# A change to a kernel

A Trainium2 kernel in raw Bass. Each change is traced through the code before it is run; then its result is given, and at the end why.

## The inputs

From the reference program:

~~~python
kernel_name = 'mk_conv_preact_d2_conv_nchw384_r2_940166'
~~~

The reference program's inputs, by name, type and shape:

~~~text
x: float32 [32, 192, 56, 56]
L0_conv_weight: float32 [192, 1, 31, 31]
L0_conv_bias_term: float32 [192]
L1_conv_weight_coord: float32 [1, 4, 2]
L1_conv_radius: float32 [1, 4, 1, 1]
L1_conv_weights: float32 [1, 192, 4]
~~~

## The kernel

This version passes the check below. Parts that the changes do not touch are left out, as marked.

~~~python
from contextlib import ExitStack
import concourse.bass as bass
from concourse import mybir
ALU = mybir.AluOpType
ACT = mybir.ActivationFunctionType
AX_X = mybir.AxisListType.X
F32 = mybir.dt.float32
F32R = mybir.dt.float32r
P = 128
B, C, H, W = 32, 192, 56, 56
GROUPS = 32
CG = C // GROUPS
BANDS = 4
HB = 16
HB_LAST = H - (BANDS - 1) * HB
RUN = HB * W
HALF = RUN // 2
HALVES = H * W // HALF
M = 2 * H
JW = W // 2
N = JW * B
BANK = 512
JH = JW // 2
WP = W + 4
JE = JH + 1
N_D = JE * B
JQ = JH // 2
JZ = JQ + 1
N_HALVED = 3 * JZ
N_OP = {1: (2 * JE + N_HALVED) * B, 2: 3 * N_D}
AT_EVEN = 0
AT_D = JE + 1
AT_D2 = AT_D + 2 * JE
AT_MEMBERS = AT_D2 + 2 * JZ
AT_ODD = AT_MEMBERS + JZ + 1
N_T = AT_ODD + JE + 1
CP = 96
CT = C // CP
K1, K2 = 31, 11
POINTS = 4
EPS = 1e-5
X_RING = 4
P_RING = 2
T_RING = 2
I_RING = 1
AHEAD = 2
FIRST, SECOND = 1, 2
F_PLACES = 2
PLACES = [0, N_OP[1], 2 * N_OP[1]]
N_PLACES = 2 * N_OP[1] + N_OP[2]
PATTERN = [x for c in range(CG) for x in ((FIRST, c), (SECOND, (c - 2) % CG))]
SLOTS = len(PATTERN)
FIRST_SLOTS = [s for s in range(SLOTS) if PATTERN[s][0] == FIRST]
SECOND_SLOTS = [s for s in range(SLOTS) if PATTERN[s][0] == SECOND]
LATE_SLOTS = [s for s in SECOND_SLOTS if PATTERN[s][1] >= CG - 2]
NORM_STEPS = 15
class Filter:
    def __init__(self, K, first_pair):
        self.K = K
        self.pad = K // 2
# ... lines 61 to 69 left out
        self.L = self.D + self.sums
        self.cell = 4
        self.slab = H * self.cell
        self.block = self.L * self.slab
        self.windows = []
        for q in range(BANDS):
            first, last = HB * q, min(H, HB * q + HB) - 1
            self.windows.append((max(0, first - self.pad), min(H - 1, last + self.pad) + 1))
        self.margin = HB - 1
        self.period = (K + self.margin) * self.cell
        self.padded = self.L * self.period + self.margin * self.cell
    def taps(self, parity_in, parity_out):
        rest = parity_in - parity_out + self.offset + self.pad
        column = rest % 2
        return column, (column - rest) // 2 - self.d0, len(range(column, self.K, 2))
    def products(self):
# ... lines 86 to 93 left out
        pairs_of_taps = range(self.halved)
        return [
            (0, 0, 2 * JE + 2 * JZ, -1, JZ, JQ, [(n, first_halved + n) for n in pairs_of_taps]),
            (3, 0, 2 * JE, -1, JZ, JQ, [(n, first_sum + 2 * n) for n in pairs_of_taps]),
            (3, JQ, 2 * JE + JZ, -1, JZ, JQ, [(n, first_sum + 2 * n + 1) for n in pairs_of_taps]),
            (1, 0, 0, -3, JE, JH, [(m, 2 * m) for m in taps]),
            (2, 0, JE, -3, JE, JH, [(m, 2 * m + 1) for m in taps]),
        ]
def slots(i):
    if not isinstance(i, int) or 2 <= i < GROUPS:
        return list(range(SLOTS))
    return [s for s in range(SLOTS) if 0 <= channel(i, s)[1] < GROUPS]
def channel(i, s):
    conv, c = PATTERN[s]
    return conv, (i if conv == FIRST else i - 2 if s in LATE_SLOTS else i - 1), c
def job(i, s):
    if isinstance(i, int) and not 2 <= i < GROUPS:
        return sum(len(slots(k)) for k in range(i)) + slots(i).index(s)
    return i * SLOTS + (s + CG - 2 - SLOTS)
def ring(i, s, size):
    return job(i if isinstance(i, int) else 2, s) % size
def first_ordinal(i, s):
    return i * CG + PATTERN[s][1]
LAST_SHORT = 8
def place(i, s):
    if isinstance(i, int) and i >= GROUPS:
        return PLACES[(job(i, s) - (GROUPS * SLOTS - LAST_SHORT)) % 3]
    return PLACES[PATTERN[s][1] % F_PLACES] if PATTERN[s][0] == FIRST else PLACES[F_PLACES]
def place_free(i, s):
    if isinstance(i, int) and i >= GROUPS:
        return job(i, s) - 2
    conv, n = PATTERN[s][0], job(i, s)
    if conv == FIRST:
        if isinstance(i, int) and i < 2:
            firsts = [(a, b) for a in range(2) for b in slots(a) if PATTERN[b][0] == FIRST]
            at = firsts.index((i, s)) - F_PLACES
            return job(*firsts[at]) + 1 if at >= 0 else 0
        return n - 3
    return n - 1
def later(i, s, k):
    here = slots(i)
    at = here.index(s) + k
    while at >= len(here):
        at -= len(here)
        i = i + 1
        here = slots(i)
        if not here:
            return None
    return i, here[at]
def earlier(i, s):
    here = slots(i)
    if s != here[0]:
        return i, here[here.index(s) - 1]
    if isinstance(i, int) and i == 0:
        return None
    return i - 1, slots(i - 1)[-1]
MEASURED = {0: [0, 1], 1: [2], 4: [3], 6: [4, 5]}
MEASURED_SECOND_GROUP = {6: [0, 1, 2], 8: [3, 4, 5]}
NORM1_SLOT = 8
LAST_FIRST = FIRST_SLOTS[-1]
def on_gpsimd(i):
    return not isinstance(i, int) or i >= 2
def norm2_group(i, s):
    if not isinstance(i, int):
        return i - 1 if s == 2 else None
    if i == 1:
        return 0 if s == 0 else None
    if i == GROUPS - 1 and s == SLOTS - 1:
        return i
    return i - 1 if 2 <= i < GROUPS and s == 2 else None
def norm_ordinal(conv, g):
    if conv == FIRST:
        return 0 if isinstance(g, int) and g == 0 else g * 2 - 1
    return norm2_ordinal(g)
def norm2_ordinal(i):
    return 2 * GROUPS - 1 if isinstance(i, int) and i == GROUPS - 1 else i * 2 + 2
def positive(value):
    return not isinstance(value, int) or value > 0
def conv_norm_kernel(nc, x, weight1, bias, coord, radius, weight2, out):
    f1, f2 = Filter(K1, -1), Filter(K2, 0)
    with ExitStack() as ctx:
        def sb(name, shape, dt=F32):
            return ctx.enter_context(nc.sbuf_tensor(name, shape, dt))
        def sem(name):
            return ctx.enter_context(nc.semaphore(name))
        raw = sb("raw", [P, X_RING, CG * RUN])
        images = sb("images", [P, I_RING, HB * WP])
        xt = sb("xt", [P, N_T * B])
        x_hi = sb("x_hi", [P, N_PLACES], F32R)
        x_lo = sb("x_lo", [P, N_PLACES], F32R)
        yt = sb("yt", [P, N])
        p2 = yt[:, 0:JH * B]
        gathered = yt[0:B, JH * B:JH * B + HALVES * CG * 6]
        toep1 = sb("toep1", [P, T_RING, f1.block], F32R)
        toep2 = sb("toep2", [P, T_RING, f2.block], F32R)
        bias_all = sb("bias_all", [P, C])
        part1 = sb("part1", [P, 2, CG, 6])
        part2 = sb("part2", [P, 2, CG, 6])
        norm1 = sb("norm1", [P, 2])
        norm2 = sb("norm2", [P, 2])
        small = sb("small", [B, 8])
        wait_carrier = sb("wait_carrier", [1, 1])
        w2_src = sb("w2_src", [CP, CT, POINTS])
        coord_all = sb("coord_all", [CP, POINTS * 2])
        radius_all = sb("radius_all", [CP, POINTS])
        radius_inverse = sb("radius_inverse", [CP, POINTS])
        acc = ctx.enter_context(nc.psum_tensor("acc", [P, P_RING, 4, BANK], F32))
        padded1 = nc.dram_tensor("padded1", [C, 2, f1.padded], F32)
        padded2 = nc.dram_tensor("padded2", [C, 2, f2.padded], F32)
        x0_landed = [sem(f"x0_landed{k}") for k in range(CG // 2)]
        x_landed = sem("x_landed")
        w_landed = sem("w_landed")
        w_later_landed = sem("w_later_landed")
        bias_landed = sem("bias_landed")
        params_landed = sem("params_landed")
        toep1_landed = [sem(f"toep1_landed{k}") for k in range(T_RING)]
        toep2_landed = [sem(f"toep2_landed{k}") for k in range(T_RING)]
        bufs_zeroed = sem("bufs_zeroed")
        area2_zeroed = sem("area2_zeroed")
        area1_zeroed = sem("area1_zeroed")
        sums_ready = sem("sums_ready")
        untapped_cleared = sem("untapped_cleared")
        acc_zeroed = sem("acc_zeroed")
        last_band_zeroed = sem("last_band_zeroed")
        toep_zeroed = sem("toep_zeroed")
        taps_chain = sem("taps_chain")
        radius_inverted = sem("radius_inverted")
        taps_laid = sem("taps_laid")
        w_hi_ready = sem("w_hi_ready")
        w_lo_ready = sem("w_lo_ready")
        padded_stored = sem("padded_stored")
        parts1_ready = sem("parts1_ready")
        parts2_ready = sem("parts2_ready")
        norm_chain = sem("norm_chain")
        var_ready = sem("var_ready")
        std_ready = sem("std_ready")
        xn_ready = sem("xn_ready")
        xt_ready = sem("xt_ready")
        xd_inner_ready = sem("xd_inner_ready")
        xd_ready = sem("xd_ready")
        hi_inner_ready = sem("hi_inner_ready")
        hi_ready = sem("hi_ready")
        lo_inner_ready = sem("lo_inner_ready")
        lo_ready = sem("lo_ready")
        p2_done = sem("p2_done")
        conv_done = sem("conv_done")
        u_done = sem("u_done")
        p2_copied = sem("p2_copied")
# ... lines 242 to 248 left out
        spare = raw[0:CP, 1:X_RING, :].rearrange("p g n -> p (g n)")
        W1_FIRST = 2 * f1.padded
        AREAS = [[0, f1.padded],
                 [W1_FIRST + K1 * K1 + k * f2.padded for k in range(4)],
                 [2 * CG * RUN, 2 * CG * RUN]]
        WORK_START = [W1_FIRST + K1 * K1, AREAS[1][3] + f2.padded, CG * RUN]
        WORKS = [2, 2, 1]
        w1_first = spare[:, W1_FIRST:W1_FIRST + K1 * K1]
        def piece(start, size):
            return spare[:, start:start + size]
        w1_later = piece(CG * RUN + f1.K * 2 * (f1.D + f1.sums), K1 * K1)
        assert CG * RUN + f1.K * 2 * (f1.D + f1.sums) + K1 * K1 <= 2 * CG * RUN
        assert AREAS[2][0] + f1.padded <= (X_RING - 1) * CG * RUN
        TEMPS = WORK_START[0] + 2 * f1.K * 2 * (f1.D + f1.sums)
        lin = piece(TEMPS, 2 * K2).rearrange("p (a k) -> p a k", a=2)
# ... lines 264 to 272 left out
        STAGES = [[(f1, 0, 0), (f1, 0, 1)],
                  [(f2, 0, 0), (f2, 0, 1), (f2, 1, 0), (f2, 1, 1)],
                  [(f1, 1, 0), (f1, 1, 1)]]
        BEFORE = [0, 2, 6, 8]
        def sums_done(k, u):
            units = [f for stage in STAGES for f, _, _ in stage][:BEFORE[k] + u + 1]
            return sum(f.sum_steps for f in units)
        def scratch(k, u):
            f = STAGES[k][0][0]
            return WORK_START[k] + (u % WORKS[k]) * (f.K * 2 * (f.D + f.sums))
        def work(k, u):
            f = STAGES[k][0][0]
            start = scratch(k, u)
            assert start + f.K * 2 * (f.D + f.sums) <= (X_RING - 1) * CG * RUN
            return spare[:, start:start + f.K * 2 * f.D].rearrange("p (k o d) -> p k o d", o=2, d=f.D)
        def work_sums(k, u):
            f = STAGES[k][0][0]
            start = scratch(k, u) + f.K * 2 * f.D
            return spare[:, start:start + f.K * 2 * f.sums].rearrange("p (k o d) -> p k o d", o=2, d=f.sums)
        def add_halved(k, u, engine):
            f = STAGES[k][u][0]
            sums = work_sums(k, u)
            return engine.tensor_tensor(sums[:, :, :, f.D // 2:], sums[:, :, :, 0:f.D // 2:2],
                                        sums[:, :, :, 1:f.D // 2:2], ALU.add)
        def padded(k, u):
            f = STAGES[k][0][0]
            return spare[:, AREAS[k][u]:AREAS[k][u] + f.padded]
        def padded_rows(k, u, part):
            f = STAGES[k][0][0]
            rows = padded(k, u)[:, 0:f.L * f.period].rearrange("p (m r o e) -> p e r o m", m=f.L, o=2, e=2)
            return rows[:, part, f.margin:f.margin + f.K, :, :]
        def margins(k, u):
            f = STAGES[k][0][0]
            rows = padded(k, u)[:, 0:f.L * f.period].rearrange("p (m n) -> p m n", m=f.L)
            return rows[:, :, 0:f.margin * f.cell], padded(k, u)[:, f.L * f.period:]
        def untapped(k, u):
            f, _, e = STAGES[k][u]
            places = []
            for o in range(2):
                _, first, count = f.taps(e, o)
                places += [work(k, u)[:, :, o, d:d + 1] for d in range(f.D) if not first <= d < first + count]
            return places
        BUFS_ZEROED = 3 + 2 * I_RING + sum(len(margins(0, u)) + len(untapped(0, u)) for u in range(len(STAGES[0])))
        def pairs(tile):
            return tile.rearrange("p (j b) -> p j b", b=B)
        def image(k):
            return images[:, k, :].rearrange("p (h w) -> p h w", w=WP)
        def xt_view(start, dims):
            return bass.AP(xt, start * B, [[N_T * B, P]] + dims)
        def transposed():
            return xt_view(AT_ODD, [[B, JE], [(AT_EVEN + 1 - AT_ODD) * B, 2], [1, B]])
        def shifted_even():
            return xt_view(AT_EVEN, [[B, 2], [1, N_D]])
        def repeated_odd():
            return xt_view(AT_ODD, [[0, 2], [1, N_D]])
        def differences_held():
            return xt_view(AT_D, [[N_D, 2], [1, N_D]])
        def differences_of_halves():
            members, evens = [2 * B, JZ], [1, B]
            return (xt_view(AT_D2, [[JZ * B, 2], [1, JZ * B]]),
                    xt_view(AT_ODD - 1, [[2 * B, 2], members, evens]), xt_view(AT_ODD, [[0, 2], members, evens]))
        def members():
            return xt[:, AT_MEMBERS * B:(AT_MEMBERS + JZ) * B], xt_view(AT_ODD, [[2 * B, JZ], [1, B]])
        def inner_operand(i, s, tile):
            if PATTERN[s][0] == FIRST:
                start, size, at = AT_D2, N_HALVED * B, place(i, s) + 2 * N_D
            else:
                start, size, at = AT_EVEN + 1, N_D, place(i, s)
            return xt[:, start * B:start * B + size], tile[:, at:at + size]
        def outer_operand(i, s, tile):
            at = place(i, s) + (0 if PATTERN[s][0] == FIRST else N_D)
            return xt[:, AT_D * B:AT_D * B + 2 * N_D], tile[:, at:at + 2 * N_D]
        def sums_view(i, s):
            return acc[:, ring(i, s, P_RING), 3, 0:JH * B].rearrange("p (s i b) -> p s i b", s=2, b=B)
        def p2_common():
            return bass.AP(yt, B, [[N, P], [0, 2], [2 * B, JQ], [1, B]])
        def p2_odd():
            return bass.AP(yt, B, [[N, P], [2 * B, JQ], [1, B]])
        def p2_by_parity():
            return bass.AP(yt, 0, [[N, P], [B, 2], [2 * B, JQ], [1, B]])
        def outer(i, s):
            return acc[:, ring(i, s, P_RING), 1:3, 0:JH * B]
        def raw_rows(g, c):
            return raw_channel(g, c).rearrange("p (h w) -> p h w", w=W)
        def raw_channel(g, c):
            return raw[:, g % X_RING, c * RUN:(c + 1) * RUN]
        def band_rows(q):
            return HB if q < BANDS - 1 else HB_LAST
        def raw_band(g, q, c0, c1):
            return raw[B * q:B * q + B, g % X_RING, c0 * RUN:c1 * RUN].rearrange(
                "p (c n) -> p c n", n=RUN)[:, :, 0:band_rows(q) * W]
        def dram_band(images, g, q, c0, c1):
            return images[:, g, c0:c1, q * RUN:q * RUN + band_rows(q) * W]
        def blocks(tile):
            return tile.rearrange("p h (j e) -> p j h e", e=2)
        block = ctx.enter_context(nc.Block())
        @block.sync
        def _(sp):
            def load_x(g):
                for q in range(BANDS):
                    sp.dma_start(raw_band(g, q, 0, CG), dram_band(x_dram, g, q, 0, CG)).then_inc(x_landed, 16)
            def load_toeplitz(m, place, f, padded, toep, landed):
                for q in range(BANDS):
                    (lo, hi), rows = f.windows[q], band_rows(q)
                    first = HB - rows
                    for e in range(2):
                        src = bass.AP(padded, m * (2 * f.padded) + e * f.padded + (lo - HB * q + f.pad + first) * f.cell,
                                      [[f.cell, rows], [f.period, f.L], [1, (hi - lo) * f.cell]])
                        slabs = toep[2 * (HB * q + first) + e:2 * HB * (q + 1):2, place, :].rearrange(
                            "p (k n) -> p k n", n=f.slab)
                        sp.dma_start(slabs[:, :, lo * f.cell:hi * f.cell].bitcast(F32), src).then_inc(landed[place], 16)
            def load_toeplitz1(m, place):
                load_toeplitz(m, place, f1, padded1, toep1, toep1_landed)
            def load_toeplitz2(m, place):
                load_toeplitz(m, place, f2, padded2, toep2, toep2_landed)
            def store(g, c0, c1):
                for q in range(BANDS):
                    sp.dma_start(dram_band(out_dram, g, q, c0, c1), raw_band(g, q, c0, c1)).then_inc(out_stored, 16)
            for c in range(0, CG, 2):
                for q in range(BANDS):
                    sp.dma_start(raw_band(0, q, c, c + 2), dram_band(x_dram, 0, q, c, c + 2)).then_inc(x0_landed[c // 2], 16)
            sp.dma_start(bias_all[:], bias.rearrange("(o c) -> o c", o=1).to_broadcast([P, C])).then_inc(bias_landed, 16)
            issued = [0]
            def store_filters(k, first=0, last=CP, units=None):
                units = units or range(len(STAGES[k]))
                sp.wait_ge(w_lo_ready, 2 * (BEFORE[k] + units[-1] + 1))
                for u in units:
                    f, t, e = STAGES[k][u]
                    target = padded1 if f is f1 else padded2
                    sp.dma_start(target[t * CP + first:t * CP + last, e, :], padded(k, u)[first:last, :]
                                 ).then_inc(padded_stored, 16)
                    issued[0] += 1
            def filters_stored():
                sp.wait_ge(padded_stored, 16 * issued[0])
            store_filters(0, 0, CG)
            filters_stored()
            sp.wait_ge(toep_zeroed, 1)
            for m in range(T_RING):
                load_toeplitz1(m, m)
            store_filters(0, CG, CP // 2)
            def filters_and_first_loads(k):
                if k == 1:
                    store_filters(0, CP // 2, CP)
                if k == 2:
                    filters_stored()
                    load_x(1)
                    sp.dma_start(w1_later, weight1[CP:2 * CP].rearrange("p o h w -> p (o h w)")).then_inc(w_later_landed, 16)
                if k == 3:
                    store_filters(1)
                if k == 4:
                    filters_stored()
                    sp.wait_ge(toep_zeroed, 2)
                    for m in range(T_RING):
                        load_toeplitz2(m, m)
                if k == 5:
                    store_filters(2, units=[0])
                if k == 8:
                    sp.wait_ge(w_lo_ready, 2 * BEFORE[3])
                    sp.wait_ge(x_landed, 16 * BANDS)
                    load_x(2)
                    store_filters(2, 0, CP // 2, units=[1])
                if k == 9:
                    store_filters(2, CP // 2, CP, units=[1])
            def next_toeplitz(i, s):
                conv, g, c = channel(i, s)
                m = g * CG + (c + T_RING)
                if not isinstance(m, int) or m < C:
                    (load_toeplitz1 if conv == FIRST else load_toeplitz2)(m, c % T_RING)
            def iteration(i):
                for s in slots(i):
                    n = job(i, s)
                    if positive(n):
                        sp.wait_ge(conv_done, n)
                        next_toeplitz(*earlier(i, s))
                    if isinstance(i, int) and i < 2:
                        filters_and_first_loads(n)
                    if s == 5 and not (isinstance(i, int) and i < 2):
                        sp.wait_ge(residual_added, job(i, 3) + 1)
                        store(i - 2, CG // 2, CG)
                    if s == 7 and not (isinstance(i, int) and (i == 0 or i + 2 >= GROUPS)):
                        if positive(i - 1):
                            sp.wait_ge(out_stored, (i - 1) * (16 * BANDS * 2))
                        sp.wait_ge(x_landed, (i + 1) * (16 * BANDS))
                        if isinstance(i, int) and i == 1:
                            filters_stored()
                        load_x(i + 2)
                    if s == SLOTS - 1:
                        sp.wait_ge(residual_added, job(i, 9) + 1)
                        store(i - 1, 0, CG // 2)
            iteration(0)
            iteration(1)
            with sp.Fori(2, GROUPS - 2) as i:
                iteration(i)
            for k in range(GROUPS - 2, GROUPS + 2):
                iteration(k)
            for c in range(CG // 2, CG):
                sp.wait_ge(residual_added, SLOTS * GROUPS - (CG - 1 - c))
                store(GROUPS - 1, c, c + 1)
            sp.wait_ge(out_stored, 16 * BANDS * (2 * GROUPS + CG // 2 - 1))
        @block.gpsimd
        def _(pool):
            def zero_last_band(g0, g1):
                missing = raw[B * (BANDS - 1):P, g0:g1].rearrange("p g (c n) -> p (g c) n", n=RUN)[:, :, HALF:RUN]
                nc.gpsimd.memset(missing, 0.0).then_inc(last_band_zeroed, 1)
            steps = [0]
            def step(ins):
                steps[0] += 1
                ins.then_inc(taps_chain, 1)
                pool.wait_ge(taps_chain, steps[0])
            def taps_11x11():
                for k in range(K2):
                    at = -1.0 + 2.0 * k / (K2 - 1)
                    nc.gpsimd.memset(lin[:, 0, k:k + 1], at)
                    step(nc.gpsimd.memset(lin[:, 1, K2 - 1 - k:K2 - k], at))
                pool.wait_ge(radius_inverted, 1)
                for p in range(POINTS):
                    for axis in range(2):
                        step(nc.gpsimd.tensor_scalar(dist_raw[:, axis, :], lin[:, axis, :],
                                                     coord_all[:, 2 * p + axis:2 * p + axis + 1], None, ALU.subtract))
                    step(nc.gpsimd.tensor_scalar(dist_part[:], dist_raw[:], 0.0, 2.0, ALU.max, ALU.mult))
                    step(nc.gpsimd.tensor_tensor(dist[:], dist_part[:], dist_raw[:], ALU.subtract))
# ... lines 494 to 528 left out
            def clear(k, zeroed):
                cleared = [x for u in range(len(set(AREAS[k]))) for x in margins(k, u)]
                cleared += [x for u in range(WORKS[k]) for x in untapped(k, u)]
                for x in cleared[:-1]:
                    nc.gpsimd.memset(x, 0.0)
                nc.gpsimd.memset(cleared[-1], 0.0).then_inc(zeroed, 1)
                pool.wait_ge(zeroed, 1)
            nc.gpsimd.memset(toep1[:].bitcast(F32), 0.0).then_inc(toep_zeroed, 1)
            pool.wait_ge(toep_zeroed, 1)
            zero_last_band(0, 1)
# ... lines 539 to 550 left out
            def differences(i, s):
                n = job(i, s)
                pool.wait_ge(xt_ready, n + 1)
                if PATTERN[s][0] == FIRST:
                    nc.gpsimd.tensor_tensor(*differences_of_halves(), ALU.subtract)
                    nc.gpsimd.tensor_copy(*members()).then_inc(xd_inner_ready, 1)
                    nc.gpsimd.tensor_tensor(differences_held(), shifted_even(), repeated_odd(), ALU.subtract
                                            ).then_inc(xd_ready, 1)
                else:
                    nc.gpsimd.tensor_tensor(differences_held(), repeated_odd(), shifted_even(), ALU.subtract
                                            ).then_inc(xd_ready, 1)
            def iteration(i):
                for s in slots(i):
                    differences(i, s)
# ... lines 565 to 569 left out
        def _(act):
            def normalise(i, s):
                n = job(i, s)
                conv, g, c = channel(i, s)
                norm = norm1 if conv == FIRST else norm2
                if c == 0:
                    act.wait_ge(norm_chain, (norm_ordinal(conv, g) + 1) * NORM_STEPS)
                if positive(n + 1 - I_RING):
                    act.wait_ge(xt_ready, n + 1 - I_RING)
                nc.scalar.activation(image(ring(i, s, I_RING))[:, :, 1:1 + W], raw_rows(g, c), ACT.Identity,
                                     bias=norm[:, 0:1], scale=norm[:, 1:2]).then_inc(xn_ready, 1)
            def high(i, s):
                n = job(i, s)
                if PATTERN[s][0] == FIRST:
                    act.wait_ge(xd_inner_ready, first_ordinal(i, s) + 1)
                else:
                    act.wait_ge(xt_ready, n + 1)
                free = place_free(i, s)
                if positive(free):
                    act.wait_ge(conv_done, free)
                source, high_part = inner_operand(i, s, x_hi)
                nc.scalar.activation(high_part, source, ACT.Copy).then_inc(hi_inner_ready, 1)
                act.wait_ge(xd_ready, n + 1)
                source, high_part = outer_operand(i, s, x_hi)
                nc.scalar.activation(high_part, source, ACT.Copy).then_inc(hi_ready, 1)
            def copy_p2(i, s):
                n = job(i, s)
                conv, g, c = channel(i, s)
                act.wait_ge(p2_done, n + 1)
                if positive(n):
                    act.wait_ge(residual_added, n)
                if conv == FIRST:
                    nc.scalar.activation(p2_odd(), pairs(acc[:, ring(i, s, P_RING), 0, 0:JQ * B]), ACT.Identity, bias=bias_all[:, bass.ds(g * CG + c, 1)]
                                         ).then_inc(p2_copied, 1)
                else:
                    nc.scalar.activation(p2, acc[:, ring(i, s, P_RING), 0, 0:JH * B], ACT.Copy).then_inc(p2_copied, 1)
            def root(f):
                act.wait_ge(var_ready, f + 1)
                nc.scalar.activation(small[:, 5:6], small[:, 4:5], ACT.Sqrt).then_inc(std_ready, 1)
            def lay_taps(k, u):
                f, t, e = STAGES[k][u]
                if u >= WORKS[k]:
                    act.wait_ge(w_lo_ready, 2 * (BEFORE[k] + u - WORKS[k] + 1))
                source = (taps2[:, t, :] if f is f2 else w1_later if t else w1_first)
                taps = source.rearrange("p (h w) -> p h w", w=f.K)
                for o in range(2):
                    column, first, count = f.taps(e, o)
                    nc.scalar.activation(work(k, u)[:, :, o, first:first + count],
                                         taps[:, ::-1, column:column + 2 * count - 1:2], ACT.Copy).then_inc(taps_laid, 1)
            def high_taps(k, u):
                f, done = STAGES[k][u][0], BEFORE[k] + u
                act.wait_ge(taps_laid, 2 * (done + 1))
                if WORKS[k] == 1 and u == 1:
                    act.wait_ge(untapped_cleared, len(untapped(k, 1)))
                    act.wait_ge(padded_stored, 16 * 11)
                nc.scalar.activation(padded_rows(k, u, 0).bitcast(F32R)[:, :, :, 0:f.D], work(k, u), ACT.Copy
                                     ).then_inc(w_hi_ready, 1)
            def high_sums(k, u):
                f, done = STAGES[k][u][0], BEFORE[k] + u
                act.wait_ge(sums_ready, sums_done(k, u))
                nc.scalar.activation(padded_rows(k, u, 0).bitcast(F32R)[:, :, :, f.D:f.L], work_sums(k, u), ACT.Copy
                                     ).then_inc(w_hi_ready, 1)
            act.dma_start(w1_first, weight1[0:CP].rearrange("p o h w -> p (o h w)")).then_inc(w_landed, 16)
            act.dma_start(w2_src[:], weight2.rearrange("o (t p) n -> p t (o n)", p=CP)).then_inc(params_landed, 16)
            act.dma_start(coord_all[:], coord.rearrange("o n e -> o (n e)").to_broadcast([CP, POINTS * 2])).then_inc(params_landed, 16)
            act.dma_start(radius_all[:], radius.rearrange("o n a b -> o (n a b)").to_broadcast([CP, POINTS])).then_inc(params_landed, 16)
            act.wait_ge(w_landed, 16)
            act.wait_ge(bufs_zeroed, BUFS_ZEROED)
            lay_taps(0, 0)
            lay_taps(0, 1)
# ... lines 640 to 643 left out
            root(0)
            act.wait_ge(last_band_zeroed, 1)
            for s in slots(0)[:AHEAD]:
                normalise(0, s)
                high(0, s)
            normalise(*later(0, 0, AHEAD))
            act.wait_ge(bias_landed, 16)
            def filter_share(n):
                if n == 1:
                    act.wait_ge(area2_zeroed, 1)
                    for u in range(2):
                        lay_taps(1, u)
                    for u in range(2):
                        high_taps(1, u)
                        high_sums(1, u)
                if n == 2:
                    for u in range(2, 4):
                        lay_taps(1, u)
                    for u in range(2, 4):
                        high_taps(1, u)
                        high_sums(1, u)
                if n == 4:
                    act.wait_ge(area1_zeroed, 1)
                    act.wait_ge(w_later_landed, 16)
                    lay_taps(2, 0)
                    high_taps(2, 0)
                    high_sums(2, 0)
                if n == 5:
                    lay_taps(2, 1)
                if n == 6:
                    high_taps(2, 1)
                    high_sums(2, 1)
            def iteration(i):
                peeled = isinstance(i, int)
                for s in slots(i):
                    after, then = later(i, s, AHEAD), later(i, s, AHEAD + 1)
                    group2 = norm2_group(i, s)
                    copy_first = PATTERN[s][0] == SECOND or on_gpsimd(i)
                    if copy_first:
                        copy_p2(i, s)
                    if after and not on_gpsimd(i):
                        high(*after)
                    if s == NORM1_SLOT and not (peeled and (i == 0 or i >= GROUPS - 1)):
                        root(i * 2 + 1)
                    if group2 is not None and PATTERN[s][0] == FIRST:
                        root(norm2_ordinal(group2))
                    if after and on_gpsimd(i):
                        high(*after)
                    if group2 is not None and PATTERN[s][0] == SECOND:
                        root(norm2_ordinal(group2))
                    if not copy_first:
                        copy_p2(i, s)
                    if peeled and i == 0 and job(i, s) == CG - 1 - AHEAD:
                        root(1)
                    if then:
                        normalise(*then)
                    if peeled and i < 2:
                        filter_share(job(i, s))
            iteration(0)
            iteration(1)
            with act.Fori(2, GROUPS - 1) as i:
                iteration(i)
            for k in range(GROUPS - 1, GROUPS + 2):
                iteration(k)
        @block.vector
        def _(dve):
            done = [0]
            def link(ins):
                done[0] += 1
                ins.then_inc(norm_chain, 1)
            def normalisation_begins(f, g, parts, parts_ready, added):
                done[0] = 0
                def settle():
                    dve.wait_ge(norm_chain, f * NORM_STEPS + done[0])
                dve.wait_ge(parts_ready, (g + 1) * (2 * CG))
                nc.vector.memset(small[:, 1:2], 0.0)
                if positive(added):
                    dve.wait_ge(residual_added, added)
                for q in range(BANDS):
                    held = min(2, HALVES - 2 * q)
                    link(nc.vector.tensor_copy(gathered[:, q * 2 * CG * 6:(q * 2 + held) * CG * 6],
# ... lines 725 to 728 left out
                dve.wait_ge(norm_chain, f * NORM_STEPS + done[0])
                nc.vector.tensor_scalar(small[:, 4:5], small[:, 3:4], EPS, None, ALU.add).then_inc(var_ready, 1)
            def normalisation_ends(f, norm, normalised=None):
                def settle():
                    dve.wait_ge(norm_chain, f * NORM_STEPS + done[0])
# ... lines 734 to 751 left out
                assert done[0] == NORM_STEPS
            def normalisation(f, g, parts, parts_ready, norm, added, normalised=None):
                normalisation_begins(f, g, parts, parts_ready, added)
                normalisation_ends(f, norm, normalised)
            def statistics(parts, parts_ready, g, c, halves=(0, 1)):
                for k in halves:
                    held = P if k == 0 else B * (BANDS - 1)
                    nc.vector.bn_stats(parts[0:held, k, c, :], raw_channel(g, c)[0:held, k * HALF:(k + 1) * HALF]
                                       ).then_inc(parts_ready, 1)
            def transpose_in(i, s):
                n = job(i, s)
                dve.wait_ge(xn_ready, n + 1)
                if positive(n):
                    dve.wait_ge(lo_ready, n)
                nc.vector.transpose(transposed(), blocks(image(ring(i, s, I_RING)))[:, :, ::-1, :]).then_inc(xt_ready, 1)
            def differences(i, s):
                n = job(i, s)
                dve.wait_ge(xt_ready, n + 1)
                if PATTERN[s][0] == FIRST:
                    nc.vector.tensor_tensor(*differences_of_halves(), ALU.subtract)
                    nc.vector.tensor_copy(*members()).then_inc(xd_inner_ready, 1)
                    nc.vector.tensor_tensor(differences_held(), shifted_even(), repeated_odd(), ALU.subtract
                                            ).then_inc(xd_ready, 1)
                else:
                    nc.vector.tensor_tensor(differences_held(), repeated_odd(), shifted_even(), ALU.subtract
                                            ).then_inc(xd_ready, 1)
            def low_inner(i, s):
                dve.wait_ge(hi_inner_ready, job(i, s) + 1)
                (source, low_part), (_, high_part) = inner_operand(i, s, x_lo), inner_operand(i, s, x_hi)
                nc.vector.tensor_tensor(low_part, source, high_part.bitcast(F32), ALU.subtract).then_inc(lo_inner_ready, 1)
            def low(i, s):
                dve.wait_ge(hi_ready, job(i, s) + 1)
                (source, low_part), (_, high_part) = outer_operand(i, s, x_lo), outer_operand(i, s, x_hi)
                nc.vector.tensor_tensor(low_part, source, high_part.bitcast(F32), ALU.subtract).then_inc(lo_ready, 1)
            def combine(i, s):
                f = first_ordinal(i, s)
                dve.wait_ge(p2_copied, job(i, s) + 1)
                dve.wait_ge(u_done, f + 1)
                nc.vector.tensor_tensor(p2_by_parity(), sums_view(i, s), p2_common(), ALU.add).then_inc(comb_ready, 1)
            def outputs(i, s):
                n = job(i, s)
                if PATTERN[s][0] == FIRST:
                    dve.wait_ge(comb_ready, first_ordinal(i, s) + 1)
                else:
                    dve.wait_ge(p2_copied, n + 1)
                dve.wait_ge(conv_done, n + 1)
                nc.vector.tensor_tensor(outer(i, s), outer(i, s), p2.unsqueeze(1).to_broadcast([P, 2, JH * B]),
                                        ALU.add).then_inc(y_ready, 1)
            def transpose_out(i, s):
                n = job(i, s)
                dve.wait_ge(y_ready, n + 1)
                if positive(n):
                    dve.wait_ge(residual_added, n)
                nc.vector.transpose(yt[:].rearrange("p (i s b) -> p s i b", s=2, b=B),
                                    outer(i, s).rearrange("p s (i b) -> p s i b", b=B)).then_inc(image_ready, 1)
            def add_residual(i, s):
                n = job(i, s)
                conv, g, c = channel(i, s)
                dve.wait_ge(image_ready, n + 1)
                rows = raw_rows(g, c).rearrange("p h (j e) -> p h j e", e=2)
                nc.vector.tensor_tensor(rows, yt[:].rearrange("p (j h e) -> p h j e", h=HB, e=2), rows, ALU.add
                                        ).then_inc(residual_added, 1)
            def statistics2(i, s, halves=(0, 1)):
                if halves[0] == 0:
                    dve.wait_ge(residual_added, job(i, s) + 1)
                    nc.vector.memset(wait_carrier[:], 0.0)
                conv, g, c = channel(i, s)
                statistics(part2, parts2_ready, g, c, halves)
            for u in range(len(STAGES[0])):
                for part in margins(0, u):
                    nc.vector.memset(part, 0.0).then_inc(bufs_zeroed, 1)
                for part in untapped(0, u):
                    nc.vector.memset(part, 0.0).then_inc(bufs_zeroed, 1)
            for at in (AT_EVEN, AT_ODD - 1, AT_ODD + JE):
                nc.vector.memset(xt[:, at * B:(at + 1) * B], 0.0).then_inc(bufs_zeroed, 1)
            for k in range(I_RING):
                nc.vector.memset(image(k)[:, :, 0:1], 0.0).then_inc(bufs_zeroed, 1)
                nc.vector.memset(image(k)[:, :, 1 + W:], 0.0).then_inc(bufs_zeroed, 1)
            dve.wait_ge(bufs_zeroed, BUFS_ZEROED)
            nc.vector.memset(acc[B * (BANDS - 1):P], 0.0).then_inc(acc_zeroed, 1)
            def sum_taps(u):
                dve.wait_ge(taps_laid, 2 * (u + 1))
                pair = work(0, u).rearrange("p k o (m s) -> p k o s m", s=2)
                for o in range(2):
                    nc.vector.tensor_tensor(work_sums(0, u)[:, :, o, 0:f1.D // 2], pair[:, :, o, 0, :], pair[:, :, o, 1, :],
                                            ALU.add).then_inc(sums_ready, 1)
                dve.wait_ge(sums_ready, sums_done(0, u) - 1)
                add_halved(0, u, nc.vector).then_inc(sums_ready, 1)
            def low_taps(u):
                dve.wait_ge(w_hi_ready, 2 * u + 1)
                nc.vector.tensor_tensor(padded_rows(0, u, 1).bitcast(F32R)[:, :, :, 0:f1.D], work(0, u),
                                        padded_rows(0, u, 0)[:, :, :, 0:f1.D], ALU.subtract).then_inc(w_lo_ready, 1)
            def low_sums(u):
                dve.wait_ge(w_hi_ready, 2 * u + 2)
                dve.wait_ge(sums_ready, sums_done(0, u))
                nc.vector.tensor_tensor(padded_rows(0, u, 1).bitcast(F32R)[:, :, :, f1.D:f1.L], work_sums(0, u),
                                        padded_rows(0, u, 0)[:, :, :, f1.D:f1.L], ALU.subtract).then_inc(w_lo_ready, 1)
            def first_statistics(k):
                dve.wait_ge(x0_landed[k], 16 * BANDS)
                for c in (2 * k, 2 * k + 1):
                    statistics(part1, parts1_ready, 0, c)
# ... lines 853 to 868 left out
            def iteration(i):
                peeled = isinstance(i, int)
                for s in slots(i):
# ... lines 872 to 882 left out
                    def second_normalisation():
                        if group2 is not None:
                            normalised = None if peeled and i == 1 else later(i, s, AHEAD if s == SLOTS - 1 else 1)
                            normalised = normalised and job(*normalised) + 1
                            if early2:
                                return normalised
                            else:
                                normalisation(norm2_ordinal(group2), group2, part2, parts2_ready, norm2, n, normalised)
# ... lines 891 to 896 left out
                    if conv == FIRST:
# ... lines 898 to 904 left out
                        if s in measured and s == min(measured):
                            dve.wait_ge(x_landed, (i + 1) * (16 * BANDS))
                        for c1 in measured.get(s, []):
                            statistics(part1, parts1_ready, i + 1, c1)
# ... lines 909 to 929 left out
                    else:
                        if measure_before:
                            statistics2(*before, (0,))
                        if after and not on_gpsimd(after[0]):
                            differences(*after)
                        if group2 is not None:
                            statistics2(*before, (1,))
                            normalised = job(*later(i, s, AHEAD)) + 1
# ... lines 938 to 940 left out
                            normalisation_ends(norm2_ordinal(group2), norm2, normalised)
                        for c1 in measured.get(s, []):
                            statistics(part1, parts1_ready, i + 1, c1, (0,))
                        outputs(i, s)
                        if measure_before and group2 is None:
                            statistics2(*before, (1,))
                        for c1 in measured.get(s, []):
                            statistics(part1, parts1_ready, i + 1, c1, (1,))
                        transpose_out(i, s)
                        low_first = after and not on_gpsimd(after[0])
                        if low_first:
                            low_inner(*after)
                            low(*after)
                        add_residual(i, s)
                        if after and not low_first and group2 is None:
                            low_inner(*after)
                            low(*after)
                    if peeled and i == 0 and n == CG - 1 - AHEAD:
                        dve.wait_ge(last_band_zeroed, 2)
                        dve.wait_ge(x_landed, 16 * BANDS)
                        for c1 in range(CG):
                            statistics(part1, parts1_ready, 1, c1)
                        normalisation(1, 1, part1, parts1_ready, norm1, n + 1, job(0, LAST_FIRST) + 1)
            iteration(0)
            iteration(1)
            with dve.Fori(2, GROUPS - 1) as i:
                iteration(i)
            for k in range(GROUPS - 1, GROUPS + 2):
                iteration(k)
        @block.tensor
        def _(pe):
            pe.wait_ge(acc_zeroed, 1)
            def toeplitz(toep, f, place, part, k):
                return bass.AP(toep, place * f.block + k * f.slab + part, [[T_RING * f.block, P], [2, M]])
            def convolve(i, s, f, toep, place_of_toep):
                n, at, p = job(i, s), place(i, s), ring(i, s, P_RING)
                done = [p2_done, None, u_done, None, conv_done] if f.halved else [p2_done, None, conv_done]
                before_outer = 3 if f.halved else 1
                for k, (bank, column, start, shift, held, count, matrices) in enumerate(f.products()):
                    if k == before_outer:
                        pe.wait_ge(lo_ready, n + 1)
                        if positive(n + 1 - P_RING):
                            pe.wait_ge(image_ready, n + 1 - P_RING)
                    def outputs(m):
                        return max(0, -(m + shift)), min(count, held - (m + shift))
                    matrices = sorted(matrices, key=lambda x: outputs(x[0])[0] - outputs(x[0])[1])
                    for m, w in matrices:
                        j0, j1 = outputs(m)
                        dst = acc[0:M, p, bank, (column + j0) * B:(column + j1) * B]
                        cols = slice(at + (start + j0 + m + shift) * B, at + (start + j1 + m + shift) * B)
                        for part, src in ((0, x_hi), (0, x_lo), (1, x_hi)):
                            last = nc.tensor.matmul(dst, toeplitz(toep, f, place_of_toep, part, w), src[:, cols],
                                                    start=(m == matrices[0][0] and part == 0 and src is x_hi),
                                                    stop=(m == matrices[-1][0] and part == 1), skip_group_check=True)
                    if done[k] is not None:
                        last.then_inc(done[k], 1)
            def iteration(i):
                for s in slots(i):
                    n = job(i, s)
                    pe.wait_ge(lo_inner_ready, n + 1)
                    if positive(n + 1 - P_RING):
                        pe.wait_ge(y_ready, n + 1 - P_RING)
                    conv, g, c = channel(i, s)
                    f, toep, landed = (f1, toep1, toep1_landed) if conv == FIRST else (f2, toep2, toep2_landed)
                    pe.wait_ge(landed[c % T_RING], g * (16 * 2 * BANDS * CG // T_RING) + 16 * 2 * BANDS * (c // T_RING + 1))
                    convolve(i, s, f, toep, c % T_RING)
            iteration(0)
            iteration(1)
            with pe.Fori(2, GROUPS) as i:
                iteration(i)
            iteration(GROUPS)
            iteration(GROUPS + 1)
_INS = ["x", "L0_conv_weight", "L0_conv_bias_term", "L1_conv_weight_coord", "L1_conv_radius", "L1_conv_weights"]
def kernel(**inputs):
    import numpy as _np
    import concourse.bacc as _bacc
    from concourse.bass_utils import run_bass_kernel_spmd as _run
    nc = _bacc.Bacc("TRN2", target_bir_lowering=False, num_devices=1)
    arrays, args = {}, []
    for name in _INS:
        a = _np.ascontiguousarray(inputs[name])
        arrays[f"in_{name}_dram"] = a
        args.append(nc.dram_tensor(f"in_{name}_dram", a.shape, mybir.dt.from_np(a.dtype), kind="ExternalInput").ap())
    out = nc.dram_tensor("out_0_dram", (B, C, H, W), F32, kind="ExternalOutput").ap()
    conv_norm_kernel(nc, *args, out)
    r = _run(nc, [arrays], core_ids=[0])
    return r.results[0]["out_0_dram"]
~~~

## The check

Each version is built for the chip and then run in the instruction-level simulator with its race detector on. The run must end, and the outputs must be finite and agree with the reference within bounds. A version can fail by a data race, a semaphore race, a deadlock, NaN or inf, wrong values, a read of memory that it has not written, or a refusal by the build. The simulator fills memory that was never written with NaN and refuses most reads of bytes that still belong to an earlier tile.

## Change 1, to the kernel above

~~~diff
--- before.py
+++ after.py
@@ -115,6 +115,10 @@
 def first_ordinal(i, s):
     return i * CG + PATTERN[s][1]
 LAST_SHORT = 8
+def last_place(i, s):
+    if not isinstance(i, int) or i < GROUPS or channel(i, s)[1] != GROUPS - 1:
+        return None
+    return {0: 0, 1: 1, 2: 2, 5: 0}.get(PATTERN[s][1])
 def place(i, s):
     if isinstance(i, int) and i >= GROUPS:
         return PLACES[(job(i, s) - (GROUPS * SLOTS - LAST_SHORT)) % 3]
@@ -214,6 +218,8 @@
         sums_ready = sem("sums_ready")
         untapped_cleared = sem("untapped_cleared")
         acc_zeroed = sem("acc_zeroed")
+        idle_cleared = sem("idle_cleared")
+        last_landed = [sem(f"last_landed{k}") for k in range(3)]
         last_band_zeroed = sem("last_band_zeroed")
         toep_zeroed = sem("toep_zeroed")
         taps_chain = sem("taps_chain")
@@ -381,6 +387,18 @@
                         slabs = toep[2 * (HB * q + first) + e:2 * HB * (q + 1):2, place, :].rearrange(
                             "p (k n) -> p k n", n=f.slab)
                         sp.dma_start(slabs[:, :, lo * f.cell:hi * f.cell].bitcast(F32), src).then_inc(landed[place], 16)
+            def load_last(c):
+                block = {0: 0, 1: 1, 2: 2, 5: 0}[c]
+                m = (GROUPS - 1) * CG + c
+                for q in range(BANDS):
+                    (lo, hi), rows = f2.windows[q], band_rows(q)
+                    first = HB - rows
+                    for e in range(2):
+                        src = bass.AP(padded2, m * (2 * f2.padded) + e * f2.padded + (lo - HB * q + f2.pad + first) * f2.cell,
+                                      [[f2.cell, rows], [f2.period, f2.L], [1, (hi - lo) * f2.cell]])
+                        slabs = toep1[2 * (HB * q + first) + e:2 * HB * (q + 1):2, 0, block * f2.block:(block + 1) * f2.block
+                                      ].rearrange("p (k n) -> p k n", n=f2.slab)
+                        sp.dma_start(slabs[:, :, lo * f2.cell:hi * f2.cell].bitcast(F32), src).then_inc(last_landed[block], 16)
             def load_toeplitz1(m, place):
                 load_toeplitz(m, place, f1, padded1, toep1, toep1_landed)
             def load_toeplitz2(m, place):
@@ -438,12 +456,29 @@
                 m = g * CG + (c + T_RING)
                 if not isinstance(m, int) or m < C:
                     (load_toeplitz1 if conv == FIRST else load_toeplitz2)(m, c % T_RING)
+            def last_filters(n):
+                at = n - (GROUPS * SLOTS - LAST_SHORT)
+                if at == 1:
+                    load_last(2)
+                    load_toeplitz2(C - 3, 0)
+                if at == 2:
+                    load_toeplitz2(C - 2, 1)
+                if at == 3:
+                    load_last(5)
             def iteration(i):
                 for s in slots(i):
                     n = job(i, s)
                     if positive(n):
                         sp.wait_ge(conv_done, n)
-                        next_toeplitz(*earlier(i, s))
+                        if isinstance(i, int) and i >= GROUPS and s != slots(GROUPS)[0]:
+                            last_filters(n)
+                        else:
+                            next_toeplitz(*earlier(i, s))
+                        if isinstance(i, int) and i == GROUPS - 1 and s == SLOTS - 1:
+                            sp.wait_ge(idle_cleared, 3)
+                            load_last(0)
+                        if isinstance(i, int) and i == GROUPS and s == slots(i)[0]:
+                            load_last(1)
                     if isinstance(i, int) and i < 2:
                         filters_and_first_loads(n)
                     if s == 5 and not (isinstance(i, int) and i < 2):
@@ -697,6 +732,12 @@
                         root(1)
                     if then:
                         normalise(*then)
+                    if peeled and i == GROUPS - 1 and s == SLOTS - 2:
+                        act.wait_ge(conv_done, job(i, s - 2) + 1)
+                        for block in range(3):
+                            nothing = bass.AP(xt, AT_EVEN * B, [[N_T * B, P], [0, f2.block]])
+                            nc.scalar.activation(toep1[:, 0, block * f2.block:(block + 1) * f2.block], nothing, ACT.Copy
+                                                 ).then_inc(idle_cleared, 1)
                     if peeled and i < 2:
                         filter_share(job(i, s))
             iteration(0)
@@ -972,6 +1013,8 @@
             pe.wait_ge(acc_zeroed, 1)
             def toeplitz(toep, f, place, part, k):
                 return bass.AP(toep, place * f.block + k * f.slab + part, [[T_RING * f.block, P], [2, M]])
+            def last_toeplitz(block, part, k):
+                return bass.AP(toep1, block * f2.block + k * f2.slab + part, [[T_RING * f1.block, P], [2, M]])
             def convolve(i, s, f, toep, place_of_toep):
                 n, at, p = job(i, s), place(i, s), ring(i, s, P_RING)
                 done = [p2_done, None, u_done, None, conv_done] if f.halved else [p2_done, None, conv_done]
@@ -989,7 +1032,10 @@
                         dst = acc[0:M, p, bank, (column + j0) * B:(column + j1) * B]
                         cols = slice(at + (start + j0 + m + shift) * B, at + (start + j1 + m + shift) * B)
                         for part, src in ((0, x_hi), (0, x_lo), (1, x_hi)):
-                            last = nc.tensor.matmul(dst, toeplitz(toep, f, place_of_toep, part, w), src[:, cols],
+                            block = last_place(i, s)
+                            stationary = (toeplitz(toep, f, place_of_toep, part, w) if block is None
+                                          else last_toeplitz(block, part, w))
+                            last = nc.tensor.matmul(dst, stationary, src[:, cols],
                                                     start=(m == matrices[0][0] and part == 0 and src is x_hi),
                                                     stop=(m == matrices[-1][0] and part == 1), skip_group_check=True)
                     if done[k] is not None:
@@ -1002,8 +1048,16 @@
                         pe.wait_ge(y_ready, n + 1 - P_RING)
                     conv, g, c = channel(i, s)
                     f, toep, landed = (f1, toep1, toep1_landed) if conv == FIRST else (f2, toep2, toep2_landed)
-                    pe.wait_ge(landed[c % T_RING], g * (16 * 2 * BANDS * CG // T_RING) + 16 * 2 * BANDS * (c // T_RING + 1))
-                    convolve(i, s, f, toep, c % T_RING)
+                    block = last_place(i, s)
+                    if block is not None:
+                        pe.wait_ge(last_landed[block], 16 * 2 * BANDS * (2 if c == 5 else 1))
+                    elif isinstance(i, int) and i >= GROUPS and g == GROUPS - 1:
+                        pe.wait_ge(landed[c - 3], (g * CG // T_RING + 1) * (16 * 2 * BANDS))
+                    else:
+                        pe.wait_ge(landed[c % T_RING],
+                                   g * (16 * 2 * BANDS * CG // T_RING) + 16 * 2 * BANDS * (c // T_RING + 1))
+                    swapped = isinstance(i, int) and i >= GROUPS and g == GROUPS - 1
+                    convolve(i, s, f, toep, (c + 1) % T_RING if swapped else c % T_RING)
             iteration(0)
             iteration(1)
             with pe.Fori(2, GROUPS) as i:
~~~

### Trace

1. The diff, in order.
 - `last_place`: block 0/1/2/0 of toep1 for last-group channels c=0,1,2,5 handled in an iteration i >= GROUPS.
 - New semaphores `idle_cleared`, `last_landed[3]`.
 - `load_last(c)`: DMAs from padded2 into toep1 place 0, sub-block `block*f2.block`.
 - sync: `last_filters(n)` replaces `next_toeplitz` after the first slot of iteration GROUPS; extra loads at i=31 s=11 and at i=32's first slot.
 - scalar: three activations zero toep1 place 0 after a `conv_done` wait.
 - tensor: `last_toeplitz`, new landed waits, swapped place for c=3,4.

2. Job numbers. PATTERN: s=0 (F,0), 1 (S,4), 2 (F,1), 3 (S,5), 4 (F,2), 5 (S,0), 6 (F,3), 7 (S,1), 8 (F,4), 9 (S,2), 10 (F,5), 11 (S,3). LATE_SLOTS = [1,3], with group i-2; other SECOND slots have group i-1. For i=32: s=1 is g=30 c=4, s=3 is g=30 c=5, s=5,7,9,11 are g=31 c=0,1,2,3. FIRST gives g=32 and is excluded. So slots(32)=[1,3,5,7,9,11]. For i=33: s=1,3 are g=31 c=4,5; s=5 has g=32, excluded. That is 8 jobs, LAST_SHORT=8. The total is 384 jobs, so jobs 376..383 are: 376 (30,4), 377 (30,5), 378 (31,0), 379 (31,1), 380 (31,2), 381 (31,3), 382 (31,4), 383 (31,5). Check job(31,11)=31*12+11+4-12=375. Good.

3. When is toep1 place 0 idle? Place 0 takes even c of FIRST, the last being (31,4) at s=8, job 372. The clear stands at s=10 on scalar and waits `conv_done` >= job(31,8)+1 = 373. Are the reads of job 372 finished by then? `done` for the halved filter is `[p2_done, None, u_done, None, conv_done]`, incremented by the last matmul; matmuls complete in program order per the Trainium skill's TensorE page. Any later load into place 0? next_toeplitz after (31,4) gives m=31*6+4+2=192, not < C=192. The last load into place 0 is m=190, which the matmul waited for through `landed`. Scalar's clear after a PE job that waited on that load is ordered transitively.

4. Could scalar deadlock on the 373 wait? It stands after copy_p2(31,10), which waits `p2_done` for job 374, and p2_done of 374 comes after conv_done of 373's count on PE. Already implied. No cycle.

5. Zero source: `nothing` reads xt at AT_EVEN with step 0, f2.block elements. AT_EVEN column 0 was memset to zero at start and is that column overwritten? `transposed()` writes start at AT_ODD for JE=15 pairs and at AT_EVEN+1; so AT_EVEN column 0 stays. differences writes AT_D=16 onward, members AT_MEMBERS onward. Zero on all P partitions. Ordering with the zeroing: scalar waited `bufs_zeroed` at its start. Legal: a step-0 free dimension on a read. Output F32R from fp32 by Copy is the same form as `high`.

6. Sizes: does 3*f2.block fit f1.block? f.block = L*slab, slab=56*4=224. D and sums sit in the partly hidden `__init__`. The products show L=D+sums; for f1, K=31, D about 16, sums = D/2 + D/4... work_sums: sums 0:D/2 are pair sums and D/2: quarter sums of 0:D//2:2, D/4 of them, giving 8+4=12, hence L=28. For f2: K=11, taps per parity are 5 or 6, D about 6; the f2 list is unseen. `N_OP[2]=3*N_D` and `done` with three entries imply three products: common, and two others. f2 sums: the pair sums of D=6 are 3, L=9. 3*9=27 <= 28. If D=6 and sum is 3, it fits. `f.D//2` with `add_halved` is only for halved. Does the first pair offset -1/0 alter this? D odd would not divide in pairs (`(m s)`, s=2), so D=6 for f2 is forced unless 8; with K=11 6 taps plus an offset is at most 6 or 8. first_pair=0 versus -1 was chosen to adapt. Lines hidden, so the total is probable, not certain. 27*224=6048 against 28*224=6272.

7. Matmul stationary view: `[[T_RING * f1.block, P], [2, M]]` with offset block*f2.block + k*slab + part. toep1's row is T_RING*f1.block, place 0. M=112, step 2 gives 224: one slab. Matches load_last's layout `toep1[..., 0, block*f2.block...]` with slab n=224. Partition step `2*(HB*q+first)+e` step 2 as in load_toeplitz. Good.

8. Does the zero cover what load_last leaves unwritten? Columns outside lo..hi per band need zero. For the last band first = HB-8 = 8: partitions 2*48..2*56 not loaded; they must be zero: the clear writes all P partitions. Sync waits `idle_cleared` >= 3 before load_last(0). load_last(1), (2), (5) come later on the same queue after that wait. Good. Windows of f2 repeat for block 0 reuse by c=5, so unwritten parts stay zero.

9. Timeline on sync. At i=31, s=11, n=375: waits conv_done 375; next_toeplitz(31,10) is FIRST c=5, m=193, none. Waits idle_cleared 3, load_last(0). Is there a deadlock? Scalar's clear comes after normalise at s=10; it needs xt_ready and so on, none dependent on sync's later loads except job loads already issued. At i=31,s=10, `then`=later by 3: job 377; high(job 376) needs place_free: job-2=374 conv_done. Fine. normalise of 377 c=5 g=30 needs xt_ready of 376. Transposition of 376 waits lo_ready 376, i.e. jobs through 375; that lo depends on hi of 375 and free place, conv_done 374. PE job 374 needs toep1 (31,5), loaded earlier after job 370; job 373 (30,2) loaded after 30,0. Progress holds.

10. Load list for SECOND at the tail. At i=32 first slot, n=376, waits conv_done 376; earlier is (31,11): channel (30,3): m=30*6+3+2=185, i.e. (30,5) into toep2 place 1. Then load_last(1). Job 376 needs (30,4) in place 0: loaded after (30,2)= job 373, at n=374. Good. n=377 (at=1): load_last(2), load_toeplitz2(189, place 0) = (31,3). Previous place 0 use was job 376, done at conv_done 377. n=378 (at=2): load_toeplitz2(190, place 1) = (31,4); place 1 last used by job 377, done at 378. n=379 (at=3): load_last(5) into block 0, used by job 378, done at 379. All ordered.

11. Tensor waits. Job 376 g=30 c=4: ordinary, landed[0] >= 30*384+128*3 with CG/T_RING=3, 16*2*4=128. Job 378: last_landed[0] >= 128. Job 379: last_landed[1] 128; 380: last_landed[2] 128; 383: last_landed[0] 256. Job 381, c=3: landed[0] >= (31*3+1)*128 = 94*128. Loads into place 0 up to group 30 are 31*3=93, plus this one = 94. Job 382, c=4: landed[1], 94*128; same 93+1. Places: swapped gives (3+1)%2=0, (4+1)%2=1. Matches. `convolve` ignores its place when block is set.

12. Semaphore races: last_landed[0] receives two sets of 8 DMAs; the first wait of 128 is met by PE before conv_done 379, after which sync issues the second set. Separate. landed[0]: set 93 was awaited by job 376, before set 94. landed[1] likewise through 377. idle_cleared: one engine, awaited at 3.

13. last_place on dynamic i: returns None. `i < GROUPS` uses integer i in peeled iterations; jobs 376, 377 have g=30, so None. Iterations 30, 31 in PE and DVE run inside Fori or peeled; sync and scalar peel 31: sync peels from 30, scalar from 31. The `peeled and i == GROUPS-1` conditions are reached.

14. Name collisions: `block` inside `load_last`, in scalar's loop and in PE's functions is local to each function, where `for block in range(3)` lives inside iteration. The outer `block` is used for `@block.vector` and is not rebound. `job` s-2=8 for s=10: valid slot.

15. Race of scalar's clear with the PE's concurrent reading of place 1 (job 374, c=5): place 1 lies at f1.block onward, disjoint if 3*f2.block <= f1.block. xt read against concurrent transposes: column 0 is disjoint from AT_EVEN+1 onwards; differences by pool write AT_D onwards. Disjoint bytes.

16. padded2's stores for late channels were awaited with filters_stored in iteration 0. The clear carries an F32R write, the DMA writes bitcast to F32 as the existing loads do.

17. The riskiest access is the first load_last into block 0 over toep1 place 0, closed by `sp.wait_ge(idle_cleared, 3)` and scalar's `conv_done` wait of 373. The open point is only the size sum resting on hidden D and sums, 27 slabs against 28. Counts, places and waits agree throughout; the forecast is a pass.

Verdict before the run: it passes the check (chance of passing: 83 in 100).

### Result

The version failed with a data race.

~~~text
RaceCondition: Single-core race (core 0)
WRITE(toep2) without proper synchronization with prior op READ(toep2) which is PE instruction #21260, but this WRITE is only synchronized with PE instructions through #21258. The current op is SDMA packets on HWDGE queue of SP (qSPDynamicHW) engines 0,1,2,3,4,5,6,7,8,9,10,11,12,13,14,15 (#3475 on engine 0).
Prior Instruction I-6024 :  PE Matmult out=[dt.float32@acc_set:[[4096, 112], [1, 448]]] in=[dt.float32r@x_lo_set:[[4896, 128], [1, 448]], dt.float32r@toep2_set+3584:[[4032, 128], [2, 112]]] start_tensor_calc=False stop_tensor_calc=False tile_size=(128, 128) tile_position=(0, 0) 
Current Instruction I-1188 :  SP DMACopy wait:S[conv_done]>=382 out=[dt.float32@toep2_set+2016:[[8064, 16], [224, 9], [1, 84]]] in=[dt.float32@padded2_set+380492:[[4, 16], [104, 9], [1, 84]]] queue=qSPDynamicHW mode=Copy oob_is_err=True cce_op=AluOpType.bypass single_packet=False ant_dge_precooked=False  update:S[toep2_landed1]+=16
~~~

## Trying a fix

The current write waits for `conv_done>=382` and starts at `toep2_set+2016`, place 1. Its source offset 380492 is 191 * 1992 + 20: channel 191, c=5 of the last group. The prior read at offset 3584 is also in place 1 (2016 + 7 * 224): job 382, c=4 by the swapped placement. Count 382 finishes only jobs through 381. The load comes from `iteration(33)`: its first slot is also 1, so `s != slots(GROUPS)[0]` is false there, and `next_toeplitz(*earlier(33, 1))` loads 186 + 3 + 2 = 191 into place 1. Step 10 leaves this load out. A repair must confine the exception to the first slot of iteration `GROUPS`; channel 191 already arrives through `load_last(5)`, so delaying the extra load would be pointless.

~~~diff
--- before.py
+++ after.py
@@ -471,5 +471,5 @@
                     if positive(n):
                         sp.wait_ge(conv_done, n)
-                        if isinstance(i, int) and i >= GROUPS and s != slots(GROUPS)[0]:
+                        if isinstance(i, int) and i >= GROUPS and (i, s) != (GROUPS, slots(GROUPS)[0]):
                             last_filters(n)
                         else:
~~~

At n=382 and n=383 `last_filters` now gets 6 and 7 and issues nothing, so place 1 keeps channel 190 through job 382. At n=376 the pair still matches, and channel 185 is loaded as before. The waits of jobs 381 and 382 still count 94 sets, and job 383 reads block 0 after 256. The remaining risk is a fault in the last two jobs that the race hid; their counts and places agree, so a pass is likely. Chance of passing: 93 in 100.

The patched version passed the check.

The pass confirms that the extra load at job 382 was the fault; the version was not run on a chip. The patch cures it: the load is no longer issued, no wait is added, and no part of the change is given up, since job 383 takes channel 191 from block 0. Confining the exception was not the only possible repair, although the try says "must": `next_toeplitz` could instead refuse the last group's c=5 for the second convolution alone, since job 374 of the first still needs its own channel 191.

## Why change 1 failed

The rule that decides is that a reload must wait for the last matmul that reads the place it overwrites; it follows from the code and the message. Before the change c=4 of the last group used place 0 and c=3, job 381, used place 1. The same wait at n=382 therefore covered the last reader of place 1.

A chip is exposed too (not run): no semaphore keeps channel 191's taps from landing while channel 190's are read.

The trace in hindsight. Step 10 went wrong by stopping. It traced n = 376, 377, 378 and 379, then closed with "All ordered", without running the sync loop at i=33. Step 1 had already recast the guard as "after the first slot of iteration GROUPS", although the test exempts that slot number in every iteration from `GROUPS` on. Step 2 had listed slots 1 and 3 for i=33, so job 382 was visibly at s=1, and step 11 put that job in place 1.

Step 12 is incomplete as well: "landed[1] likewise through 377" holds for the set before the last filters, but it misses a further set of 8 DMAs on `toep2_landed1`, issued at n=382. Sync orders that set neither after job 382's wait nor after the increments which that wait counts, so the semaphore was exposed too; the patched version issues no such set. Step 17's "Counts, places and waits agree throughout" falls with these.

The size doubt of step 6 was not the fault: the message shows the 9 slabs of f2 that the trace supposed.

To carry over. When a peeled tail replaces loads under a slot test, evaluate the test for every remaining job, including later iterations that reuse the slot number. When buffer places are swapped, recheck each load that still uses the old place and wait against the new reader.
